# A change to a kernel

A Trainium2 kernel in raw Bass. Each change is traced through the code before it is run; then its result is given, and at the end why.

## The inputs

From the reference program:

~~~python
kernel_name = 'mk_audio_tower_d2_tok_audfeat1024_r4_3ebbc2'
~~~

The reference program's inputs, by name, type and shape:

~~~text
x: float32 [64, 375, 256]
L0_tok_conv_w: float32 [256, 256, 2]
L0_tok_conv_b: float32 [256]
L0_tok_ln_gamma: float32 [256]
L0_tok_ln_beta: float32 [256]
L0_attn_qkv_proj: float32 [768, 256]
L0_attn_qkv_bias: float32 [768]
L0_attn_out_proj: float32 [256, 256]
L0_attn_out_bias: float32 [256]
L0_ffn_w_gate: float32 [704, 256]
L0_ffn_w_up: float32 [704, 256]
L0_ffn_w_down: float32 [256, 704]
L1_attn_omega: float32 [64, 64]
L1_attn_wq: float32 [1024, 256]
L1_attn_wk: float32 [1024, 256]
L1_attn_wv: float32 [1024, 256]
L1_attn_wo: float32 [256, 1024]
L1_attn_bo: float32 [256]
L1_ffn_ln_gamma: float32 [256]
L1_ffn_ln_beta: float32 [256]
L1_ffn_fc1_q: int32 [256, 1024]
L1_ffn_fc1_scales: float32 [2, 1024]
L1_ffn_fc1_bias: float32 [1024]
L1_ffn_fc2_q: int32 [1024, 256]
L1_ffn_fc2_scales: float32 [8, 256]
L1_ffn_fc2_bias: float32 [256]
~~~

## The kernel

This version passes the check below. Parts that the changes do not touch are left out, as marked.

~~~python
import numpy as np
from contextlib import ExitStack
import concourse.bass as bass
from concourse import mybir
fp32 = mybir.dt.float32
fp32r = mybir.dt.float32r
int32 = mybir.dt.int32
ALU = mybir.AluOpType
ACT = mybir.ActivationFunctionType
AX = mybir.AxisListType
BATCH, SEQ, DM = 64, 375, 256
TOK = (SEQ + 1) // 2
EPS = 1e-5
KC = DM // 128
# ... lines 15 to 17 left out
F0 = 704
GW = F0 // 2
BLOCK = 16
F0C = [(c * 128, min(128, F0 - c * 128)) for c in range((F0 + 127) // 128)]
GROUPS = (F0 + 127) // 128
# ... lines 23 to 38 left out
NT = QT * 128
# ... lines 40 to 47 left out
def wait_for(eng, sem, count, last, per=1):
    if isinstance(count, int):
        count = min(count, last)
        if count <= 0:
            return
    eng.wait_ge(sem, count * per)
class Steps:
    def __init__(self, eng, sem, tile, per):
        self.eng, self.sem, self.base, self.n, self.per = eng, sem, tile * per, 0, per
    def add(self, instruction):
        instruction.then_inc(self.sem, 1)
        self.n += 1
    def wait(self):
        self.eng.wait_ge(self.sem, self.base + self.n)
# ... lines 62 to 64 left out
    def end(self):
        assert self.n == self.per, (self.n, self.per)
# ... lines 67 to 81 stand in the diff
                             small[:rows, k, :nb].unsqueeze(2).broadcast_to([rows, nb, BLOCK]), ALU.mult)
def fp4_round2(dve, st, v, m, out):
    st.add(dve.scalar_tensor_tensor(v, m, MAGIC, v, ALU.max, ALU.subtract))
    st.wait()
    st.add(dve.scalar_tensor_tensor(out, m, MAGIC, v, ALU.max, ALU.subtract))
# ... lines 87 to 102 left out
def row_bc(ap, rows):
    return ap.rearrange("(a n) -> a n", a=1).broadcast_to([rows, ap.shape[0]])
def layer0(nc, x, conv_w, conv_b, tok_g, tok_b, qkv_w, q_b, k_b, v_b, out_w, out_b, gate_w, up_w, down_w,
           h2_dram, ident, eps, exponent, w1, w1_loaded, wq, wk, wv, wo):
    with ExitStack() as ctx:
        def sb(name, shape, dt=fp32):
            return ctx.enter_context(nc.sbuf_tensor(name, shape, dt))
        def sem(name):
            return ctx.enter_context(nc.semaphore(name))
        conv_sb = sb("conv_sb", [128, 2 * KC, DM])
# ... lines 113 to 124 stand in the diff
        ln1 = sb("ln1", [128, DM])
        ln1T = sb("ln1T", [128, KC, 128])
# ... lines 127 to 137 left out
        ln2 = sb("ln2", [128, DM])
        xq = sb("xq", [128, DM])
        xqT = sb("xqT_hi", [128, KC, 128], fp32r), sb("xqT_lo", [128, KC, 128], fp32r)
# ... lines 141 to 147 stand in the diff
        binade_x, small_x = sb("binade_x", [128, DM]), sb("small_x", [128, 3, DM // BLOCK])
        stats, moments, rstd = sb("stats", [128, 3, 6]), sb("moments", [128, 3, 2]), sb("rstd", [128, 3, 1])
        nbias = sb("nbias", [128, 3, 1])
        psum = [ctx.enter_context(nc.psum_tensor(f"bank{i}", [128, 512], fp32)) for i in range(2)]
        tp, cv = psum
        sc = ctx.enter_context(nc.psum_tensor("sc", [128, 2, 512], fp32))
        pt = ctx.enter_context(nc.psum_tensor("pt", [128, 2, 512], fp32))
# ... lines 155 to 160 stand in the diff
        wraw = {"gate": sb("graw", [128, GROUPS, DM]), "up": sb("uraw", [128, GROUPS, DM]), "down": sb("draw", [128, KC, F0])}
        wflat = {n: t[:].rearrange("p j k -> p (j k)") for n, t in wraw.items()}
        width = {"gate": GROUPS * DM, "up": GROUPS * DM, "down": KC * F0}
        wsmall_t = {n: sb(f"{n}_small", [128, 3, width[n] // BLOCK]) for n in wraw}
# ... lines 165 to 176 stand in the diff
        def exists(t, lag):
            return not isinstance(t, int) or 0 <= t - lag < TILES
        def wait(eng, name, count, per=1):
            wait_for(eng, S[name], count, TILES, per)
        def wait_step(eng, name, tile, per, k):
            if isinstance(tile, int) and not 0 <= tile < TILES:
# ... lines 183 to 185 left out
        def bank_free(eng, t, prior, others):
            for name, tile, per, k in prior + (others if isinstance(t, int) else []):
                wait_step(eng, name, tile, per, k)
        def wait_stored(eng, name, t, par):
            if not isinstance(t, int) or t >= 0:
# ... lines 191 to 201 left out
                slot(t, t % 2)
        with nc.Block() as block:
# ... lines 204 to 210 stand in the diff
                    wait(sp, "h2_ready", w + 1)
                    for j in range(2):
                        dst = h2_dram[:, bass.ds(2 * w + j, 1), :].rearrange("b a d -> b (a d)")
                        sp.dma_start(dst, h2[par][64 * j:64 * j + 64, :]).then_inc(S[f"h2_stored{par}"], 16)
# ... lines 215 to 219 left out
                def weights(t):
                    if t == 0:
                        sp.dma_start(conv_sb[:], conv_w.rearrange("(c p) n -> p c n", p=128)).then_inc(wconv, 16)
                        load(0, 0)
                        for n, src in (("gate", gate_w), ("up", up_w)):
                            rows = 128 * (GROUPS - 1)
                            sp.dma_start(wraw[n][:, 0:GROUPS - 1, :], src[0:rows, :].rearrange("(j p) k -> p j k", p=128))\
                                .then_inc(W[n]["loaded"], 16)
                            sp.dma_start(wraw[n][0:LAST, GROUPS - 1, :], src[rows:F0, :]).then_inc(W[n]["loaded"], 16)
                            if n == "gate":
                                for dst, v in ((convb_bc, conv_b), (tokg_bc, tok_g), (tokb_bc, tok_b)):
                                    sp.dma_start(dst[:], row_bc(v, 128)).then_inc(wsmall, 16)
                                for dst, v in ((qb_col, q_b), (kb_col, k_b), (vb_col, v_b)):
                                    sp.dma_start(dst[:], v).then_inc(wsmall, 16)
                                for dst, v in ((q_sb, qkv_w[0]), (k_sb, qkv_w[1]), (v_sb, qkv_w[2])):
                                    sp.dma_start(dst[:], v.rearrange("(c p) n -> p c n", p=128)).then_inc(wqkv, 16)
                                sp.dma_start(outw_sb[:], out_w.rearrange("(c p) n -> p c n", p=128)).then_inc(wout, 16)
                                sp.dma_start(outb_bc[:], row_bc(out_b, 128)).then_inc(wout, 16)
                        sp.dma_start(wraw["down"][:], down_w.rearrange("(c p) k -> p c k", p=128)).then_inc(W["down"]["loaded"], 16)
                    if t == 5:
                        for dst, v in (("wq_sb", wq), ("wk_sb", wk), ("wv_sb", wv), ("wo_sb", wo)):
                            sp.dma_start(w1[dst][:], v.rearrange("(c p) n -> p c n", p=128)).then_inc(w1_loaded, 16)
                slots(sp, slot, weights)
                for par in range(2):
                    wait_stored(sp, "h2_stored", TILES - 2 + (TILES + par) % 2, par)
            @block.tensor
            def _(pe):
# ... lines 247 to 251 left out
                def v_product(t):
                    bank_free(pe, t, [("hh_step", t - 4, HH, HH)], [("vblk_ready", t - 2, 4, 4)])
# ... lines 254 to 258 left out
                                                 ln1T[:, c, 64 * n:64 * n + 64], v_sb[:, c, 128 * e:128 * (e + 1)],
                                                 start=c == 0, stop=c == KC - 1)
# ... lines 261 to 270 stand in the diff
                              [("attT_copied", t - 3, 1, 1), ("xqT_split", t - 4, 1, 1)])
                    wait(pe, "xq_ready", t - 2)
                    transposes(tp, [(128 * c, xq[:, 128 * c:128 * (c + 1)]) for c in range(KC)], "xq_transposed")
                def scores(t):
                    if isinstance(t, int) and t == 1:
                        pe.wait_ge(wfold, 6 + 2 * KC)
                    wait(pe, "qk_copied", t, QK)
                    wait(pe, "att_step", t - 1, ATT)
                    pe.sem_inc(S["scores_seen"], 1)
                    for c in range(KC):
                        for r in range(2):
                            for n in range(2):
                                p = slice(64 * r, 64 * r + 64)
# ... lines 284 to 291 left out
                def gate(t, r):
                    if isinstance(t, int) and t == 3 and r == 0:
                        pe.wait_ge(wlow, 8)
                    if r == 0:
                        bank_free(pe, t, [("qk_copied", t - 1, QK, QK)], [("hh_step", t - 4, HH, 3)])
# ... lines 297 to 300 left out
                def up(t, r):
                    if r == 0:
                        bank_free(pe, t, [("vblk_ready", t - 1, 4, 4)], [("hh_step", t - 4, HH, HH)])
# ... lines 304 to 306 left out
                def att_transpose(t):
                    bank_free(pe, t, [("xqT_split", t - 3, 1, 1)],
                              [("ln1T_copied", t - 1, 1, 1), ("attT_copied", t - 3, 1, 1)])
                    wait(pe, "att_step", t - 1, ATT)
                    av = att[:].rearrange("p h d -> p (h d)")
# ... lines 312 to 319 stand in the diff
                    last.then_inc(S["hq_transposed"], 1)
                def outproj(t):
                    bank_free(pe, t, [("y_step", t, YS, 1)], [("h2_ready", t - 5, 1, 1), ("h1_step", t - 3, H1S, 1)])
                    wait(pe, "attT_copied", t - 1)
                    for c in range(KC):
                        last = pe.matmul(cv[:, 0:DM], attT[:, c, :], outw_sb[:, c, :], start=c == 0, stop=c == KC - 1)
# ... lines 326 to 335 stand in the diff
                              [("xqT_split", t - 3, 1, 1), ("ln1T_copied", t - 1, 1, 1)])
                    wait(pe, "ln1_ready", t + 1)
                    transposes(tp, [(128 * c, ln1[:, 128 * c:128 * (c + 1)]) for c in range(KC)], "ln1_transposed")
# ... lines 339 to 345 stand in the diff
                                            P[:, 2 * i:2 * i + 2, :], ident[:])
                    last.then_inc(S["p_transposed"], 1)
                def qk_product(t):
                    if isinstance(t, int) and t == 0:
                        value_bias()
                        pe.wait_ge(wqkv, 16 * 3)
                    bank_free(pe, t, [("hh_step", t - 3, HH, 3)], [("qk_copied", t - 1, QK, QK)])
# ... lines 353 to 359 left out
                def pv_product(t, par):
                    wait(pe, "PT_copied", t)
# ... lines 362 to 409 left out
                def weight_rows(n, c, h):
                    for j in range(3 * h, 3 * h + 3):
                        rows = 128 if j < GROUPS - 1 else LAST
                        o = 128 * (j - 3 * h)
                        last = pe.transpose(pt[:, h, o:o + rows], wraw[n][0:rows, j, 128 * c:128 * (c + 1)],
                                            ident[0:rows, 0:rows])
                    last.then_inc(wtrans, 1)
# ... lines 417 to 423 stand in the diff
                    for c in range(KC):
                        last = pe.matmul(sc[:, 0, 0:DM], vb_wide[:, c, :], outw_sb[:, c, :], start=c == 0, stop=c == KC - 1)
                    last.then_inc(vbias, 1)
                def weight_jobs(n):
                    i = ("gate", "up").index(n)
                    pe.wait_ge(W[n]["ready"], 1)
                    pe.wait_ge(S["PT_copied"], 1)
                    for k in range(2 * KC):
                        if 4 * i + k >= 2:
                            pe.wait_ge(wlow, 4 * i + k - 1)
                        weight_rows(n, k // 2, k % 2)
                def down_jobs():
                    pe.wait_ge(W["down"]["ready"], 1)
                    pe.wait_ge(S["PT_copied"], 3)
# ... lines 438 to 444 stand in the diff
                        last.then_inc(wtrans, 1)
                slots(pe, slot, weights)
            @block.scalar
            def _(act):
                def copy(dst, src, done):
                    act.activation(dst, src, ACT.Copy).then_inc(S[done], 1)
# ... lines 451 to 464 left out
                def h1_copy(t, par):
                    wait_step(act, "h1_step", t - 3, H1S, 1)
                    wait(act, "h2_ready", t - 4)
                    copy(h1b[par][:], h1[par][:], "h1b_ready")
                def v_copy(t, par):
                    wait(act, "v_done", t)
                    wait(act, "pv_done", t - 2)
                    for e in range(2):
                        p = slice(64 * e, 64 * e + 64)
                        for n in range(2):
                            c = e * (D0 + 1)
                            copy(vblk[par][p, :, n, c:c + D0],
# ... lines 477 to 484 left out
                def att_copy(t):
                    wait(act, "att_transposed", t - 1)
                    wait(act, "outproj_done", t - 2)
                    copy(attT[:], tp[:, 0:256], "attT_copied")
                def exponentials(t):
                    wait(act, "shift_step", t, SHIFT)
                    act.activation(P[:], P[:], ACT.Exp, scale=SCALE0).then_inc(S["probs_ready"], 1)
# ... lines 492 to 499 stand in the diff
                    copy(ln1T[:], tp[:, 0:256], "ln1T_copied")
                    if isinstance(t, int) and t == 0:
                        weight_magnitude("gate")
                def probs_copy(t):
                    wait(act, "p_transposed", t)
                    wait(act, "pv_done", t - 1)
                    copy(PT[:].rearrange("p i t -> p (i t)"), pt[:].rearrange("p a b -> p (a b)"), "PT_copied")
                def xq_magnitude(t):
                    wait_step(act, "xq_step", t - 2, XQ, XM)
                    magnitude(binade_x[:], ln2[:], "xabs_ready")
                def hq_magnitude(t):
                    wait(act, "hv_ready", t - 2)
                    wait(act, "hqb_step", t - 3, ROUND2_OPS)
                    magnitude(binade[:], hh[:], "habs_ready")
                def xq_copy(t):
                    wait(act, "xq_transposed", t - 2)
                    wait(act, "up_done", t - 3, 2)
                    copy(xqT[0][:], tp[:, 0:256].rearrange("p (c t) -> p c t", c=KC), "xqT_copied")
                def normalize(dst, src, k, done):
                    act.activation(dst, src, ACT.Identity, bias=nbias[:, k, :], scale=rstd[:, k, :]).then_inc(S[done], 1)
                def ln0_normalize(t):
                    wait(act, "rs0", t + 1, 4)
                    wait(act, "gb_step", t, 3)
                    wait(act, "ln1_ready", t)
                    normalize(h0[:], y0[:], 0, "ln0")
                def ln1_normalize(t):
                    wait(act, "rs1", t + 1, 4)
                    wait(act, "ln1_transposed", t)
                    normalize(ln1[:], h0[:], 1, "ln1_ready")
                def ln2_normalize(t, par):
# ... lines 530 to 540 stand in the diff
                        down_copy()
                    if exists(t, 3):
# ... lines 543 to 553 left out
                    if isinstance(t, int) and t == 2:
                        weight_high("up")
                    if exists(t, 0):
# ... lines 557 to 572 stand in the diff
                    if isinstance(t, int) and t == 0:
                        weight_magnitude("up")
                    if isinstance(t, int) and t == 2:
                        weight_magnitude("down")
                def weight_magnitude(n):
                    act.wait_ge(W[n]["scaled"], 1)
# ... lines 579 to 584 stand in the diff
                    return slice(384 * h, min(F0, 384 * (h + 1)))
                def weight_high(n):
                    i = ("gate", "up").index(n)
                    for k in range(2 * KC):
# ... lines 589 to 591 left out
                        copy_weight((gate_w0, up_w0)[i][0][:, c, w], pt[:, h, 0:w.stop - w.start])
                def down_copy():
                    for c in range(KC):
                        k = slice(128 * c, 128 * (c + 1))
                        for h in range(2):
# ... lines 597 to 604 stand in the diff
            @block.vector
            def _(dve):
                def row_statistics(st, k, src):
                    st.wait()
                    st.add(dve.bn_stats(stats[:, k, :], src))
                def row_moments(st, k):
                    st.wait_alone(S["stats_seen"])
                    st.add(dve.bn_aggr(moments[:, k, :], stats[:, k, :]))
                    st.end()
                def hq_round(z):
                    wait(dve, "habs_ready", z + 1)
                    wait(dve, "hq_transposed", z)
                    st = Steps(dve, S["hqb_step"], z, ROUND2_OPS)
                    fp4_round2(dve, st, hh[:], binade[:], hq[:])
                    st.end()
                def conv_read(t):
                    wait(dve, "conv_done", t + 1)
                    wait(dve, "ln0", t)
                    st = Steps(dve, S["y_step"], t, YS)
# ... lines 624 to 638 left out
                def glu_gate(z, r):
                    wait_step(dve, "tanh_done", z, 2, r + 1)
                    if r == 0:
                        wait(dve, "hqb_step", z, ROUND2_OPS)
# ... lines 643 to 649 left out
                def hq_scales(z):
                    wait(dve, "hq_ready", z)
                    wait(dve, "hh_step", z + 1, HH)
                    st = Steps(dve, S["hqa_step"], z, SCALE_OPS)
                    fp4_scales(dve, st, hh[:], small, 128, F0, gain=2.0)
                    st.end()
                def h1_add(y, par):
                    wait(dve, "outproj_done", y + 1)
                    wait(dve, "gb_step", y + 1, 3)
                    wait(dve, "h1b_ready", y - 1)
                    st = Steps(dve, S["h1_step"], y, H1S)
                    st.add(dve.tensor_tensor(h1[par][:], cv[:, 0:DM], h0b[par][:], ALU.add))
                    return st
                def h2_add(w, par):
                    wait(dve, "down_done", w + 1)
# ... lines 665 to 676 stand in the diff
                def xq_round(y, st):
                    wait(dve, "xabs_ready", y + 1)
                    wait(dve, "xq_transposed", y)
                    fp4_round2(dve, st, ln2[:], binade_x[:], xq[:])
                    st.end()
                def att_divide(y):
# ... lines 683 to 686 left out
                    st.add(dve.reciprocal(rden[:], o[:, :, D0]))
                    st.wait()
                    st.add(dve.tensor_tensor(att[:], o[:, :, 0:D0], rden[:].unsqueeze(2).broadcast_to([128, H0, D0]),
                                             ALU.mult))
                    st.end()
                def xq_low(t):
# ... lines 693 to 698 stand in the diff
                    n_st.add(dve.bn_stats(stats[:, 1, :], h0[:]))
                    return n_st
                def slot(t, par):
# ... lines 702 to 705 left out
                        xq_low(t)
                    if exists(t, 0):
# ... lines 708 to 723 stand in the diff
                        dve.wait_ge(vbias, 1)
                        dve.tensor_tensor(outb_bc[:], outb_bc[:], sc[:, 0, 0:DM], ALU.add).then_inc(wfold, 1)
                        weight_scales("up", 2)
                        weight_round("gate")
                    if isinstance(t, int) and t == 1:
                        dve.wait_ge(S["rs1"], 4 * 2)
# ... lines 730 to 734 left out
                    if isinstance(t, int) and t == 2:
                        weight_low("up")
                    if exists(t, 3):
                        glu_gate(t - 3, 1)
# ... lines 739 to 748 stand in the diff
                        att_divide(t - 1)
                    if isinstance(t, int) and t == 2:
# ... lines 751 to 753 left out
                def weight_scales(n, pieces):
# ... lines 755 to 757 left out
                    fp4_scales(dve, st, wflat[n], wsmall_t[n], 128, width[n])
                    st.end()
                def weight_round(n):
                    dve.wait_ge(W[n]["abs"], 1)
                    st = Steps(dve, W[n]["round"], 0, ROUND2_OPS)
                    fp4_round2(dve, st, wflat[n], wmag[n][:], wflat[n])
                    st.end()
                def weights(t):
                    if t == 0:
                        for n in ("gate", "up"):
                            dve.memset(wraw[n][LAST:128, GROUPS - 1, :], 0.0).then_inc(wpad, 1)
# ... lines 769 to 775 left out
                        dve.wait_ge(wconv, 16)
                        for kk in range(2):
# ... lines 778 to 783 stand in the diff
                        dve.tensor_tensor(rowmask[:], eighths[:, 0:4], eighths[:, 4:8], ALU.add).then_inc(wfold, 1)
                        dve.wait_ge(wfold, 5 + KC)
                        for c in range(KC):
                            dve.tensor_scalar(kb_masked[:, c, :], rowmask[:], kb_col[:, c:c + 1], None, ALU.mult)\
                                .then_inc(wfold, 1)
                        weight_scales("gate", 2)
                def weight_low(n):
                    i = ("gate", "up").index(n)
                    for k in range(2 * KC):
                        c, h = k // 2, k % 2
                        dve.wait_ge(whigh, 4 * i + k + 1)
                        w = split(h)
                        hi, lo = (x[:, c, w] for x in (gate_w0, up_w0)[i])
# ... lines 797 to 802 stand in the diff
                def rsqrt(t, k):
                    name = f"rs{k}"
                    pool.tensor_tensor(rstd[:, k, :], moments[:, k, 1:2], eps[:, 0:1], ALU.add).then_inc(S[name], 1)
                    pool.tensor_scalar(nbias[:, k, :], moments[:, k, 0:1], -1.0, None, ALU.mult).then_inc(S[name], 1)
                    pool.wait_ge(S[name], 4 * t + 1)
# ... lines 808 to 821 stand in the diff
                        wait(pool, "ln0", t + 1)
# ... lines 823 to 828 stand in the diff
                        weight_scaled("gate")
                        weight_scaled("up")
                    if isinstance(t, int) and t == 1:
# ... lines 832 to 836 left out
                    if exists(t, 3):
                        wait(pool, "hqa_step", t - 2, SCALE_OPS)
                        fp4_scaled(pool, hh[:], hh[:], small, 2, 128, F0).then_inc(S["hv_ready"], 1)
                    if exists(t, 2):
                        wait(pool, "xq_step", t - 1, XQ)
                        fp4_scaled(pool, xq[:], xq[:], small_x, 1, 128, DM).then_inc(S["xq_ready"], 1)
                def weight_scaled(n):
                    pool.wait_ge(W[n]["scales"], SCALE_OPS)
                    fp4_scaled(pool, wflat[n], wflat[n], wsmall_t[n], 2, 128, width[n]).then_inc(W[n]["scaled"], 1)
                def weight_values(n):
                    pool.wait_ge(W[n]["round"], ROUND2_OPS)
                    fp4_scaled(pool, wflat[n], wflat[n], wsmall_t[n], 1, 128, width[n]).then_inc(W[n]["ready"], 1)
                def weights(t):
                    if t == 0:
# ... lines 851 to 860 left out
                                           pattern=[[-D0, 8]], channel_multiplier=1).then_inc(wconst, 1)
# ... lines 862 to 867 stand in the diff
                        pool.wait_ge(wfold, 6 + 2 * KC)
# ... lines 869 to 871 left out
def product3(pe, out, lhs, rhs, start, stop):
    pe.matmul(out, lhs[0], rhs[1], start=start, stop=False)
    pe.matmul(out, lhs[1], rhs[0], start=False, stop=False)
    return pe.matmul(out, lhs[0], rhs[0], start=False, stop=stop)
def layer1(nc, omega, bo, ln_g, ln_b, fc1_q, fc1_s, fc1_b, fc2_q, fc2_s, fc2_b, h2_dram, out, ident, eps, exponent,
           w1, w1_memory, w1_loaded):
    GCH = SLOTS * CH
    with ExitStack() as ctx:
        def sb(name, shape, dt=fp32):
            return ctx.enter_context(nc.sbuf_tensor(name, shape, dt))
        def split(name, shape):
            return sb(name + "_hi", shape, fp32r), sb(name + "_lo", shape, fp32r)
        def sem(name):
            return ctx.enter_context(nc.semaphore(name))
# ... lines 886 to 896 left out
        cload, cconst, cstep, csplit = sem("cload"), sem("cconst"), sem("cstep"), sem("csplit")
        czero = sem("czero")
        q1_loaded, q2_loaded, s2_loaded = sem("q1_loaded"), sem("q2_loaded"), sem("s2_loaded")
        with ExitStack() as tmp:
# ... lines 901 to 905 left out
            with nc.Block() as block:
                @block.sync
                def _(sp):
                    sp.dma_start(q1[:], fc1_q.rearrange("(c p) n -> p c n", p=GROUP)).then_inc(q1_loaded, 16)
                    sp.dma_start(q2[:], fc2_q.rearrange("(c p) n -> p c n", p=GROUP)).then_inc(q2_loaded, 16)
                    sp.dma_start(w2[:].rearrange("p c n -> p (c n)"),
                                 row_bc(fc2_s.rearrange("c n -> (c n)"), 128)).then_inc(s2_loaded, 16)
                    for dst, src in ((bo_bc, bo), (lng_bc, ln_g), (lnb_bc, ln_b), (fc2b_bc, fc2_b)):
                        sp.dma_start(dst[:], row_bc(src, 128)).then_inc(cload, 16)
                    sp.dma_start(fc1b[:], fc1_b).then_inc(cload, 16)
                    sp.dma_start(fc1s[:], fc1_s).then_inc(cload, 16)
                    sp.wait_ge(cconst, 1)
                    for h in range(2):
                        p = slice(64 * h, 64 * h + 64)
                        sp.dma_start(omega2[p, p], omega).then_inc(cload, 16)
# ... lines 921 to 944 left out
                def _(act):
                    def high(dst, src):
                        act.activation(dst, src, ACT.Copy).then_inc(csplit, 1)
# ... lines 948 to 957 left out
                def _(dve):
                    def low(dst, src, hi, n):
                        dve.wait_ge(csplit, n)
                        dve.tensor_tensor(dst[:], src, hi[:].bitcast(fp32), ALU.subtract).then_inc(cstep, 1)
# ... lines 962 to 970 left out
                    dve.tensor_scalar(fc1_w[:], q1[:], -128.0, None, ALU.add).then_inc(cstep, 1)
# ... lines 972 to 975 left out
                    dve.scalar_tensor_tensor(w2[:], q2[:], -128.0, w2[:], ALU.add, ALU.mult).then_inc(cstep, 1)
# ... lines 977 to 987 left out
        xT, hT = split("xT1", [128, KC, NT]), split("hT", [128, KC, NT])
# ... lines 989 to 1002 left out
        S = {n: sem(n) for n in (
# ... lines 1004 to 1013 left out
        def wait(eng, name, slot_count, per=1):
            wait_for(eng, S[name], slot_count, SLOTS, per)
# ... lines 1016 to 1040 left out
        def run_place(table, s, c, n, par, lag=0):
# ... lines 1042 to 1049 left out
        with nc.Block() as block:
            @block.sync
            def _(sp):
                def step(s, c, par):
                    if c == 1 and has_slot(s + 1):
                        wait(sp, "xn_ready", s + 1, QT)
                        wait(sp, "h3_start", s + 1)
# ... lines 1057 to 1062 left out
                    if c == 2 and has_slot(s - 3):
                        wait(sp, "out_ready", s - 2, 8)
# ... lines 1065 to 1071 left out
                for par in range(2):
                    sp.wait_ge(S[f"out_stored{par}"], 48 * ((SLOTS + 1 - par) // 2))
            @block.tensor
            def _(pe):
                read = [[], []]
                def bank_free(i):
                    for name, count in read[i]:
                        pe.wait_ge(S[name], count)
                    read[i].clear()
                def c1_qk(s, c, g):
                    if c == 0:
                        wait(pe, "xT_lo", s + 1, KC)
# ... lines 1084 to 1099 left out
                def c3_scores(g, b):
# ... lines 1101 to 1103 left out
                    pe.sem_inc(S["scores_seen"], 1)
# ... lines 1105 to 1224 left out
            def _(act):
                def copy(dst, src, done):
                    act.activation(dst, src, ACT.Copy).then_inc(S[done], 1)
# ... lines 1228 to 1298 left out
            def _(dve):
                def low(dst, src, hi, done):
                    dve.tensor_tensor(dst, src, hi.bitcast(fp32), ALU.subtract).then_inc(S[done], 1)
# ... lines 1302 to 1330 left out
                def xn_transpose(s):
                    for k in range(KC):
                        dve.wait_ge(S["xT_hi"], s * 2 + (k + 1))
# ... lines 1334 to 1338 left out
                def add_rows(s, j, dst, ready, added):
                    if j > 0:
                        dve.wait_ge(S[added], s * 8 + 2 * j)
                    for i, q in enumerate((slice(0, 2), slice(2, 3))):
                        dve.wait_ge(S[ready], s * 8 + (2 * j + (i + 1)))
                        d = dst[:, q, :].rearrange("p q d -> p (q d)")
                        dve.tensor_tensor(d, A_flat[:, DM * q.start:DM * q.stop], d, ALU.add).then_inc(S[added], 1)
# ... lines 1346 to 1353 left out
                def fc1(s, f):
                    dve.wait_ge(S["fc1_done"], s * (2 * FC) + (2 * f + 2))
                    dve.wait_ge(S[f"pre_step{f % 2}"], s * 8 + (2 * (f // 2) + 1))
                    dve.scalar_tensor_tensor(pre[f % 2][:], A[:, 1, 0:NT], fc1s[:, FC + f:FC + f + 1], pre[f % 2][:],
                                             ALU.mult, ALU.add).then_inc(S[f"pre_step{f % 2}"], 1)
                def fc1_y(s, f):
                    dve.wait_ge(S["tanh_done"], s * FC + (f + 1))
                    y = tanh_y[f % 2][:]
                    dve.scalar_tensor_tensor(y, y, 1.0, pre[f % 2][:], ALU.add, ALU.mult).then_inc(S["y_ready"], 1)
                def statistics(s, k, src, name):
# ... lines 1364 to 1366 left out
                    st.wait_alone(S["stats_seen"])
# ... lines 1368 to 1370 left out
                def normalize(s, k, dst, src, name):
                    for q in range(QT):
                        dve.tensor_scalar(dst[:, q, :], src[:, q, :], moments[:, k, q, 0:1], rstd[:, k, q:q + 1],
                                          ALU.subtract, ALU.mult).then_inc(S[name], 1)
# ... lines 1375 to 1414 left out
            def _(pool):
                def rsqrt(s, k, name):
                    pool.tensor_tensor(rstd[:, k, :], moments[:, k, :, 1], eps[:, 0:QT], ALU.add).then_inc(S[name], 1)
# ... lines 1418 to 1421 left out
                def fc1_lo(s, f):
                    pool.wait_ge(S["y_hi"], s * FC + (f + 1))
                    pool.tensor_tensor(yT[1][:, f % RING, :], tanh_y[f % 2][:], yT[0][:, f % RING, :].bitcast(fp32),
                                       ALU.subtract).then_inc(S["y_lo"], 1)
                def slot_work(s, c, par):
                    if c == 0 and has_slot(s - 2):
# ... lines 1428 to 1430 left out
                        pool.tensor_tensor(x4[:], x4[:], bc(lnb_bc), ALU.add).then_inc(S["h5_gb"], 1)
                    if c == 1 and has_slot(s):
# ... lines 1433 to 1435 left out
                        pool.tensor_tensor(h3[par][:], hx[:], bc(bo_bc), ALU.add).then_inc(S["h3_start"], 1)
                    if c == 2 and has_slot(s - 2):
                        r = res[par]
                        pool.wait_ge(S["res_step"], (s - 2) * 2 + 1)
                        pool.tensor_tensor(r[:], r[:], bc(fc2b_bc), ALU.add).then_inc(S["res_step"], 1)
# ... lines 1441 to 1448 left out
                    if c == 7 and has_slot(s - 1):
# ... lines 1450 to 1455 left out
                        pool.tensor_tensor(r[:], h3[1 - par][:], x4[:], ALU.add).then_inc(S["res_step"], 1)
                def step(s, c, par):
# ... lines 1458 to 1460 left out
                    if has_chunk(g):
                        wait_g(pool, "sq_hi", g + 1)
                        pool.tensor_tensor(sqs[1][:], sq[:], sqs[0][:].bitcast(fp32), ALU.subtract).then_inc(S["sq_lo"], 1)
# ... lines 1464 to 1506 left out
~~~

## The check

Each version is built for the chip and then run in the instruction-level simulator with its race detector on. The run must end, and the outputs must be finite and agree with the reference within bounds. A version can fail by a data race, a semaphore race, a deadlock, NaN or inf, wrong values, a read of memory that it has not written, or a refusal by the build. The simulator fills memory that was never written with NaN and refuses most reads of bytes that still belong to an earlier tile.

## Change 1, to the kernel above

~~~diff
--- before.py
+++ after.py
@@ -67,15 +67,19 @@
 def blocks(ap):
     return ap.rearrange("p (b k) -> p b k", k=BLOCK)
 SCALE_OPS, ROUND2_OPS = 4, 2
-def fp4_scales(dve, st, x, small, rows, width, gain=1.0):
+def fp4_amax(dve, st, x, small, rows, width):
+    st.add(dve.tensor_reduce(small[:rows, 0, :width // BLOCK], blocks(x), AX.X, ALU.max, apply_absolute_value=True))
+def fp4_inverse(dve, st, small, rows, width, gain=1.0):
     amax, scale, inv = (small[:rows, k, :width // BLOCK] for k in range(3))
-    st.add(dve.tensor_reduce(amax, blocks(x), AX.X, ALU.max, apply_absolute_value=True))
     st.wait()
     st.add(dve.tensor_scalar(scale, amax, 1.0 / (6.0 * gain), 1e-12, ALU.mult, ALU.max))
     st.wait()
     st.add(dve.tensor_scalar(inv, scale, gain * NUDGE, None, ALU.mult))
     st.wait()
     st.add(dve.reciprocal(inv, inv))
+def fp4_scales(dve, st, x, small, rows, width, gain=1.0):
+    fp4_amax(dve, st, x, small, rows, width)
+    fp4_inverse(dve, st, small, rows, width, gain)
 def fp4_scaled(eng, out, x, small, k, rows, width):
     nb = width // BLOCK
     return eng.tensor_tensor(blocks(out), blocks(x),
@@ -113,12 +117,14 @@
         q_sb, k_sb, v_sb = (sb(n, [128, KC, DM]) for n in ("q_sb", "k_sb", "v_sb"))
         outw_sb = sb("outw_sb", [128, KC, DM])
         gate_w0, up_w0 = (tuple(sb(f"{n}_{p}", [128, KC, F0], fp32r) for p in ("hi", "lo")) for n in ("gate", "up"))
-        down_sb = sb("down_sb", [128, len(F0C), DM])
+        down_w0 = tuple(sb(f"down_{p}", [128, len(F0C), DM], fp32r) for p in ("hi", "lo"))
         convb_bc, tokg_bc, tokb_bc, outb_bc = (sb(n, [128, DM]) for n in ("convb_bc", "tokg_bc", "tokb_bc", "outb_bc"))
         qb_col, kb_col, vb_col = (sb(n, [128, KC]) for n in ("qb_col", "kb_col", "vb_col"))
         vb_wide = sb("vb_wide", [128, KC, 128])
         eighths, rowmask, kb_masked = sb("eighths", [128, 8]), sb("rowmask", [128, 4]), sb("kb_masked", [128, KC, 4])
+        conv_w0 = tuple(sb(f"conv_{p}", [128, 2 * KC, DM], fp32r) for p in ("hi", "lo"))
         xT = [sb(f"xT{i}", [128, 2 * KC, 128]) for i in range(2)]
+        xTs = sb("xT_hi", [128, 2 * KC, 128], fp32r), sb("xT_lo", [128, 2 * KC, 128], fp32r)
         y0 = sb("y0", [128, DM])
         h0 = sb("h0", [128, DM])
         h0b = [sb(f"h0b{i}", [128, DM]) for i in range(2)]
@@ -141,7 +147,7 @@
         tanh_g = sb("tanh_g", [128, GW])
         hh = sb("hh", [128, F0])
         hq = sb("hq", [128, F0])
-        hqT = sb("hqT", [128, len(F0C), 128])
+        hqT = tuple(sb(f"hqT_{p}", [128, len(F0C), 128], fp32r) for p in ("hi", "lo"))
         h2 = [sb(f"h2_{i}", [128, DM]) for i in range(2)]
         binade = sb("binade", [128, F0])
         small = sb("small", [128, 3, 128])
@@ -155,6 +161,7 @@
         gu = ctx.enter_context(nc.psum_tensor("gu", [128, 2, 512], fp32))
         wconv, wsmall, wqkv, wout = sem("wconv"), sem("wsmall"), sem("wqkv"), sem("wout")
         wconst, vones, wfold, vbias = sem("wconst"), sem("vones"), sem("wfold"), sem("vbias")
+        wconv_hi, wconv_lo = sem("wconv_hi"), sem("wconv_lo")
         wpad, wtrans, whigh, wlow, wdown = sem("wpad"), sem("wtrans"), sem("whigh"), sem("wlow"), sem("wdown")
         W = {n: {k: sem(f"{n}_{k}") for k in ("loaded", "scales", "scaled", "abs", "round", "ready")}
              for n in ("gate", "up", "down")}
@@ -165,12 +172,12 @@
         wmag = {n: sb(f"{n}_mag", [128, width[n]]) for n in wraw}
         LAST = F0 - 128 * (GROUPS - 1)
         S = {n: sem(n) for n in (
-            "stats_seen", "scores_seen", "rs0", "rs1", "rs2", "x_loaded0", "x_loaded1", "conv_done", "y_step", "ln0", "gb_step", "st1",
+            "stats_seen", "scores_seen", "rs0", "rs1", "rs2", "x_loaded0", "x_loaded1", "x_high", "x_low", "conv_done", "y_step", "ln0", "gb_step", "st1",
             "ln1_ready", "ln1_transposed", "ln1T_copied", "qk_done", "v_done", "qk_copied", "vblk_ready",
             "scores_done", "shift_step", "probs_ready", "p_transposed", "PT_copied", "pv_done", "att_step",
             "att_transposed", "attT_copied", "outproj_done", "h1_step", "h1b_ready", "ln2_ready", "xq_step", "xabs_ready", "xq_ready",
             "xq_transposed", "xqT_copied", "xqT_split", "gate_done", "up_done", "tanh_done", "hh_step", "hqa_step", "hv_ready", "habs_ready", "hqb_step",
-            "hq_ready", "hq_transposed", "hqT_copied", "down_done", "h2_ready", "h2_stored0", "h2_stored1")}
+            "hq_ready", "hq_transposed", "hqT_copied", "hqT_split", "down_done", "h2_ready", "h2_stored0", "h2_stored1")}
         QK, YS, H1S, ST1, HH, SHIFT, ATT = KC + 4 * KC, 3, 3, 2, 4, 2, 2
         XM = SCALE_OPS + 1
         XQ = XM + ROUND2_OPS
@@ -204,7 +211,7 @@
             @block.sync
             def _(sp):
                 def load(t, par):
-                    wait(sp, "conv_done", t - 1)
+                    wait(sp, "x_low", t - 1)
                     sp.dma_start(xT[par][:].rearrange("p c t -> p (c t)"), x[bass.ds(t * 128, 128), :])\
                         .then_inc(S[f"x_loaded{par}"], 16)
                 def store(w, par):
@@ -261,10 +268,10 @@
                     last.then_inc(S["v_done"], 1)
                 def conv(t, par):
                     bank_free(pe, t, [("h2_ready", t - 5, 1, 1)], [("h1_step", t - 3, H1S, 1), ("y_step", t - 1, YS, 1)])
-                    pe.wait_ge(S[f"x_loaded{par}"], t * 8 + (16 - 8 * par))
+                    wait(pe, "x_low", t + 1)
                     for c in range(2 * KC):
-                        last = pe.matmul(cv[:, 0:DM], xT[par][:, c, :], conv_sb[:, c, :], start=c == 0,
-                                         stop=c == 2 * KC - 1)
+                        last = product3(pe, cv[:, 0:DM], [x[:, c, :] for x in xTs], [w[:, c, :] for w in conv_w0],
+                                        c == 0, c == 2 * KC - 1)
                     last.then_inc(S["conv_done"], 1)
                 def xq_transpose(t):
                     bank_free(pe, t, [("ln1T_copied", t - 1, 1, 1)],
@@ -312,8 +319,8 @@
                     transposes(tp, [(128 * c, av[:, 128 * c:128 * (c + 1)]) for c in range(KC)], "att_transposed")
                 def hq_transpose(t):
                     if isinstance(t, int) and t == 4:
-                        pe.wait_ge(wdown, 6)
-                    bank_free(pe, t, [("PT_copied", t - 2, 1, 1)], [("hqT_copied", t - 5, 2, 2)])
+                        pe.wait_ge(wlow, 8 + 6)
+                    bank_free(pe, t, [("PT_copied", t - 2, 1, 1)], [("hqT_split", t - 5, 2, 2)])
                     wait(pe, "hq_ready", t - 3)
                     for f, (o, w) in enumerate(F0C):
                         last = pe.transpose(pt[0:w, f // 4, 128 * (f % 4):128 * (f % 4 + 1)], hq[:, o:o + w], ident[:])
@@ -326,10 +333,10 @@
                     last.then_inc(S["outproj_done"], 1)
                 def down(t):
                     bank_free(pe, t, [("h1_step", t - 2, H1S, 1)], [("y_step", t, YS, 1), ("h2_ready", t - 5, 1, 1)])
-                    wait(pe, "hqT_copied", t - 3, 2)
+                    wait(pe, "hqT_split", t - 3, 2)
                     for f, (o, w) in enumerate(F0C):
-                        last = pe.matmul(cv[:, 0:DM], hqT[0:w, f, :], down_sb[0:w, f, :], start=f == 0,
-                                         stop=f == len(F0C) - 1)
+                        last = product3(pe, cv[:, 0:DM], [x[0:w, f, :] for x in hqT], [x[0:w, f, :] for x in down_w0],
+                                        f == 0, f == len(F0C) - 1)
                     last.then_inc(S["down_done"], 1)
                 def ln1_transpose(t):
                     bank_free(pe, t, [("attT_copied", t - 2, 1, 1)],
@@ -339,7 +346,7 @@
                 def p_transpose(t):
                     if isinstance(t, int) and t == 2:
                         pe.wait_ge(wlow, 8)
-                    bank_free(pe, t, [("hqT_copied", t - 4, 2, 2)], [("PT_copied", t - 2, 1, 1)])
+                    bank_free(pe, t, [("hqT_split", t - 4, 2, 2)], [("PT_copied", t - 2, 1, 1)])
                     wait(pe, "probs_ready", t)
                     for i in range(PAIRS):
                         last = pe.transpose(pt[:, i // 4, 128 * (i % 4):128 * (i % 4 + 1)],
@@ -417,7 +424,7 @@
                 def weights(t):
                     if t == 0:
                         pe.wait_ge(vones, 8)
-                        pe.wait_ge(wfold, 4)
+                        pe.wait_ge(wconv_lo, 1)
                 def value_bias():
                     pe.wait_ge(wfold, 4 + KC)
                     pe.wait_ge(wout, 32)
@@ -438,7 +445,7 @@
                     for k in range(2 * KC):
                         c, h = k // 2, k % 2
                         if k >= 2:
-                            pe.wait_ge(wdown, 2 * c - 1 if h == 0 else 3 * c)
+                            pe.wait_ge(wlow, 8 + (2 * c - 1 if h == 0 else 3 * c))
                         for f, (b, w) in list(enumerate(F0C))[3 * h:3 * h + 3]:
                             last = pe.transpose(pt[0:w, h, 128 * (f - 3 * h):128 * (f - 3 * h + 1)],
                                                 wraw["down"][:, c, b:b + w], ident[:])
@@ -492,8 +499,9 @@
                 def hq_copy(t):
                     wait(act, "hq_transposed", t - 3)
                     wait(act, "down_done", t - 4)
-                    copy(hqT[:, 0:5, :], pt[:].rearrange("p a b -> p (a b)")[:, 0:640], "hqT_copied")
-                    copy(hqT[0:64, 5, :], pt[0:64, 1, 128:256], "hqT_copied")
+                    copy(hqT[0][:, 0:5, :], pt[:].rearrange("p a b -> p (a b)")[:, 0:640].rearrange("p (f t) -> p f t", t=128),
+                         "hqT_copied")
+                    copy(hqT[0][0:64, 5, :], pt[0:64, 1, 128:256], "hqT_copied")
                 def ln1_copy(t):
                     wait(act, "ln1_transposed", t + 1)
                     wait(act, "v_done", t)
@@ -530,11 +538,19 @@
                     wait(act, "rs2", t - 1, 4)
                     wait(act, "xq_step", t - 2, XQ)
                     normalize(ln2[:], h1[par][:], 2, "ln2_ready")
+                def x_copy(t, par):
+                    act.wait_ge(S[f"x_loaded{par}"], t * 8 + (16 - 8 * par))
+                    wait(act, "conv_done", t)
+                    copy(xTs[0][:], xT[par][:], "x_high")
                 def slot(t, par):
                     if exists(t, 3):
                         xq_copy(t)
                     if exists(t, 1):
                         v_copy(t, 1 - par)
+                    if exists(t, 3):
+                        h1_copy(t, 1 - par)
+                    if exists(t, -1):
+                        x_copy(t + 1, 1 - par)
                     if isinstance(t, int) and t == 2:
                         weight_high("gate")
                     if isinstance(t, int) and t == 4:
@@ -557,16 +573,14 @@
                         ln1_normalize(t)
                     if exists(t, 2):
                         ln2_normalize(t, par)
-                    if exists(t, 3):
-                        h1_copy(t, 1 - par)
                     if exists(t, 0):
                         ln1_copy(t)
                     if exists(t, 1):
                         probs_copy(t)
+                    if exists(t, 3):
+                        hq_magnitude(t)
                     if exists(t, 2):
                         xq_magnitude(t)
-                    if exists(t, 3):
-                        hq_magnitude(t)
                     if exists(t, 0):
                         k_copy(t)
                         q_copy(t)
@@ -579,6 +593,9 @@
                     act.activation(wmag[n][:], wflat[n], ACT.Abs, scale=SLOPE).then_inc(W[n]["abs"], 1)
                 def weights(t):
                     if t == 0:
+                        x_copy(0, 0)
+                        act.wait_ge(wfold, 4)
+                        act.activation(conv_w0[0][:], conv_sb[:], ACT.Copy).then_inc(wconv_hi, 1)
                         act.wait_ge(wsmall, 16 * 6)
                         act.wait_ge(wfold, 5 + 2 * KC)
                 def split(h):
@@ -597,8 +614,8 @@
                             act.wait_ge(wtrans, 8 + 2 * c + h + 1)
                             o = pt[:, h, 0:384].rearrange("p (f k) -> p f k", k=128)
                             n = 3 - h
-                            act.activation(down_sb[:, 3 * h:3 * h + n, k], o[:, 0:n, :], ACT.Copy).then_inc(wdown, 1)
-                        act.activation(down_sb[0:LAST, 5, k], o[0:LAST, 2, :], ACT.Copy).then_inc(wdown, 1)
+                            act.activation(down_w0[0][:, 3 * h:3 * h + n, k], o[:, 0:n, :], ACT.Copy).then_inc(wdown, 1)
+                        act.activation(down_w0[0][0:LAST, 5, k], o[0:LAST, 2, :], ACT.Copy).then_inc(wdown, 1)
                 def copy_weight(dst, src):
                     act.activation(dst, src, ACT.Copy).then_inc(whigh, 1)
                 slots(act, slot, weights)
@@ -665,12 +682,14 @@
                     wait(dve, "h1b_ready", w + 1)
                     wait_stored(dve, "h2_stored", w - 2, par)
                     dve.tensor_tensor(h2[par][:], cv[:, 0:DM], h1b[par][:], ALU.add).then_inc(S["h2_ready"], 1)
-                def xq_scales(y):
+                def xq_amax(y):
                     wait(dve, "xq_ready", y)
                     wait(dve, "ln2_ready", y + 1)
                     st = Steps(dve, S["xq_step"], y, XQ)
-                    fp4_scales(dve, st, ln2[:], small_x, 128, DM)
+                    fp4_amax(dve, st, ln2[:], small_x, 128, DM)
                     return st
+                def xq_scales(st):
+                    fp4_inverse(dve, st, small_x, 128, DM)
                 def xq_scaled(st):
                     st.wait()
                     st.add(fp4_scaled(dve, ln2[:], ln2[:], small_x, 2, 128, DM))
@@ -693,6 +712,13 @@
                     wait(dve, "xqT_copied", t - 2)
                     dve.tensor_tensor(xqT[1][:], tp[:, 0:256].rearrange("p (c t) -> p c t", c=KC), xqT[0][:].bitcast(fp32),
                                       ALU.subtract).then_inc(S["xqT_split"], 1)
+                def hq_low(t):
+                    wait(dve, "hqT_copied", t - 3, 2)
+                    dve.tensor_tensor(hqT[1][:, 0:5, :],
+                                      pt[:].rearrange("p a b -> p (a b)")[:, 0:640].rearrange("p (f t) -> p f t", t=128),
+                                      hqT[0][:, 0:5, :].bitcast(fp32), ALU.subtract).then_inc(S["hqT_split"], 1)
+                    dve.tensor_tensor(hqT[1][0:64, 5, :], pt[0:64, 1, 128:256], hqT[0][0:64, 5, :].bitcast(fp32),
+                                      ALU.subtract).then_inc(S["hqT_split"], 1)
                 def ln0_statistics(t):
                     n_st = Steps(dve, S["st1"], t, ST1)
                     wait_step(dve, "gb_step", t, 3, 2)
@@ -708,16 +734,21 @@
                         row_moments(y_st, 0)
                     if isinstance(t, int) and t == 2:
                         weight_low("gate")
+                    if isinstance(t, int) and t == 4:
+                        down_low()
                     if exists(t, 1):
                         s_st = score_max(t - 1)
                         score_shift(t - 1, s_st)
                     if exists(t, 3):
                         glu_gate(t - 3, 0)
                         glu_up(t - 3, 0)
+                    if exists(t, 4):
+                        hq_low(t)
+                    if exists(t, 0):
+                        n_st = ln0_statistics(t)
                     if exists(t, 2):
                         h_st = h1_add(t - 2, par)
                     if exists(t, 0):
-                        n_st = ln0_statistics(t)
                         row_moments(n_st, 1)
                     if isinstance(t, int) and t == 0:
                         dve.wait_ge(wout, 32)
@@ -739,10 +770,12 @@
                         glu_up(t - 3, 1)
                         hq_scales(t - 3)
                     if exists(t, 2):
-                        x_st = xq_scales(t - 2)
-                        xq_scaled(x_st)
+                        x_st = xq_amax(t - 2)
                     if exists(t, 4):
                         h2_add(t - 4, par)
+                    if exists(t, 2):
+                        xq_scales(x_st)
+                        xq_scaled(x_st)
                     if exists(t, 2):
                         xq_round(t - 2, x_st)
                     if exists(t, 1):
@@ -778,6 +811,10 @@
                             for c in range(KC):
                                 w = conv_sb[:, kk * KC + c, c * 128:(c + 1) * 128]
                                 dve.scalar_tensor_tensor(w, ident[:], 0.5, w, ALU.mult, ALU.add).then_inc(wfold, 1)
+                        dve.wait_ge(wfold, 4)
+                        dve.wait_ge(wconv_hi, 1)
+                        dve.tensor_tensor(conv_w0[1][:], conv_sb[:], conv_w0[0][:].bitcast(fp32), ALU.subtract)\
+                            .then_inc(wconv_lo, 1)
                         dve.wait_ge(wsmall, 16 * 6)
                         for c in range(KC):
                             dve.tensor_copy(vb_wide[:, c, :], vb_col[:, c:c + 1].broadcast_to([128, 128])).then_inc(wfold, 1)
@@ -797,6 +834,14 @@
                         dve.tensor_tensor(lo, pt[:, h, 0:w.stop - w.start], hi.bitcast(fp32), ALU.subtract).then_inc(wlow, 1)
                 def split(h):
                     return slice(384 * h, min(F0, 384 * (h + 1)))
+                def down_low():
+                    for c in range(KC):
+                        k = slice(128 * c, 128 * (c + 1))
+                        for h, p, g, count in ((0, 128, slice(0, 3), 1), (1, 128, slice(3, 5), 3), (1, LAST, slice(5, 6), 3)):
+                            dve.wait_ge(wdown, 3 * c + count)
+                            hi, lo = (x[0:p, g, k] for x in down_w0)
+                            o = pt[0:p, h, 0:384].rearrange("p (f k) -> p f k", k=128)[:, g.start - 3 * h:g.stop - 3 * h, :]
+                            dve.tensor_tensor(lo, o, hi.bitcast(fp32), ALU.subtract).then_inc(wlow, 1)
                 slots(dve, slot, weights)
             @block.gpsimd
             def _(pool):
@@ -808,14 +853,18 @@
                     pool.tensor_tensor(rstd[:, k, :], rstd[:, k, :], exponent[:, 0:1], ALU.pow).then_inc(S[name], 1)
                     pool.wait_ge(S[name], 4 * t + 3)
                     pool.tensor_tensor(nbias[:, k, :], nbias[:, k, :], rstd[:, k, :], ALU.mult).then_inc(S[name], 1)
+                def x_low(t, par):
+                    wait(pool, "x_high", t + 1)
+                    pool.tensor_tensor(xTs[1][:], xT[par][:], xTs[0][:].bitcast(fp32), ALU.subtract)\
+                        .then_inc(S["x_low"], 1)
                 def slot(t, par):
+                    if exists(t, 4):
+                        wait(pool, "hqb_step", t - 3, ROUND2_OPS)
+                        fp4_scaled(pool, hq[:], hq[:], small, 1, 128, F0).then_inc(S["hq_ready"], 1)
                     if exists(t, 1):
                         pool.wait_ge(S["gb_step"], 3 * (t - 1) + 2)
                         wait_step(pool, "h1_step", t - 3, H1S, 1)
                         pool.tensor_tensor(h0b[1 - par][:], h0[:], outb_bc[:], ALU.add).then_inc(S["gb_step"], 1)
-                    if exists(t, 4):
-                        wait(pool, "hqb_step", t - 3, ROUND2_OPS)
-                        fp4_scaled(pool, hq[:], hq[:], small, 1, 128, F0).then_inc(S["hq_ready"], 1)
                     if exists(t, 0):
                         wait(pool, "y_step", t + 1, YS)
                         rsqrt(t, 0)
@@ -823,6 +872,9 @@
                         pool.tensor_tensor(h0[:], h0[:], tokg_bc[:], ALU.mult).then_inc(S["gb_step"], 1)
                         pool.wait_ge(S["gb_step"], 3 * t + 1)
                         pool.tensor_tensor(h0[:], h0[:], tokb_bc[:], ALU.add).then_inc(S["gb_step"], 1)
+                    if exists(t, -1):
+                        x_low(t + 1, 1 - par)
+                    if exists(t, 0):
                         wait(pool, "st1", t + 1, ST1)
                         rsqrt(t, 1)
                     if isinstance(t, int) and t == 0:
@@ -862,6 +914,7 @@
                         pool.wait_ge(wconst, 8)
                         pool.affine_select(out=eighths[:], in_=eighths[:], compare_op=ALU.is_ge, fill=0.0,
                                            base=D0 - 1, pattern=[[D0, 8]], channel_multiplier=-1).then_inc(wconst, 1)
+                        x_low(0, 0)
                         pool.wait_ge(wsmall, 16 * 6)
                     if t == 1:
                         weight_values("gate")
~~~

### Trace

1. Hunks in order.
- `fp4_scales` is split into `fp4_amax` and `fp4_inverse`.
- `down_sb` becomes the fp32r pair `down_w0`; `conv_w0` and `xTs` are new pairs; `hqT` becomes a pair.
- New semaphores: `wconv_hi`, `wconv_lo`, `x_high`, `x_low`, `hqT_split`.
- SP `load` waits on `x_low` instead of `conv_done`.
- PE `conv` and `down` use `product3` into `cv`; `hq_transpose`, `p_transpose`, `down_jobs` and `weights` wait on `wlow`, `hqT_split`, `wconv_lo`.
- ACT: `hq_copy` writes `hqT[0]`; `x_copy` is new; `h1_copy` moves early; `hq_magnitude` moves before `xq_magnitude`; `conv_w0[0]` and `down_w0[0]` are written.
- DVE: `xq_amax`/`xq_scales` split around `h2_add`; `hq_low`, `down_low`, `conv_w0[1]` are new; `ln0_statistics` moves before `h1_add`.
- Pool: `x_low` is new; the `hq` scaling moves first.

2. SBUF space, bytes per partition. Growth: `down` pair +6144, `conv_w0` +8192, `xTs` +4096, `hqT` +3072, total 21504. Printed large tensors after the change: gate/up pairs 4×5632 = 22528, `wraw` 17920, `wmag` 17920, `wsmall_t` 3360, q/k/v/out 8192, `conv_sb` 4096, the four new pairs 30720, `xT` 4096, four broadcasts 4096, `hh`/`hq`/`binade` 8448, `xqT` 2048, rows of width DM about 10000. That is near 130 KiB. Lines 127 to 137 and `w1` are left out, so the total cannot be formed; the printed large tensors leave about 78 KiB. The five semaphores are few against the 256 on the core, of which some are reserved.

3. The fp4 split. The adds are still reduce, scale, inv, reciprocal: 4 = `SCALE_OPS`. `fp4_inverse` opens with `st.wait()`, so `amax` is complete before use. `h2_add` between the halves increments `h2_ready` and leaves the `xq_step` count alone.

4. `xT[par]` and its load. Readers are now `x_copy` (ACT) and `x_low` (Pool). `load(2, 0)` waits `x_low >= 1`, the Pool read of tile 0, which itself waited `x_high >= 1`, the ACT read. Both readers are done before the overwrite. `x_copy` waits `t * 8 + 16 - 8 * par`: t=0 gives 16, t=1 gives 16 on `x_loaded1`, t=2 gives 32 on `x_loaded0`, which fits one load of 16 per tile of that parity. In which slot SP issues `load(t+1)` is in lines 215 to 219, left out.

5. `xTs`, single-buffered. `x_copy(t)` overwrites `xTs[0]` after `conv_done >= t`, so conv(t−1) has finished; conv(t−1) waited `x_low >= t`, so Pool's read of `xTs[0]` for tile t−1 is finished too. `x_low(t)` overwrites `xTs[1]` after `x_high >= t+1`, which follows `conv_done >= t`. conv(t) waits `x_low >= t+1`. First trip: `x_copy(0, 0)` and `x_low(0, 0)` stand in the `weights` blocks. Last trip: `exists(t, -1)` is false at t = TILES−1, so there are TILES increments in all. The chain is closed.

6. Can `x_copy(t+1)` early in ACT slot t block? Besides its load, it needs conv(t): `x_low(t)` from Pool slot t−1, `h2_ready >= t-4` from DVE slot t−1, `h1_step` of tile t−3 and `y_step` of tile t−1 from DVE slot t−1. All that conv(t) needs here lie in earlier slots. Pool's `x_low(t+1)` in slot t needs only that copy. The PE work ahead of conv(t) in its slot is in left-out lines.

7. `h1_copy(t)` moved early. It waits for `h1_step` tile t−3 step 1 (`h1_add(t-3)`, DVE slot t−1) and `h2_ready >= t-4` (`h2_add(t-5)`, DVE slot t−1, the last reader of that `h1b` parity). Its waits travel with it and refer to the previous slot. `ln2_normalize(t, par)` reads `h1[par]`, the other parity.

8. Conv weights. DVE folds `conv_sb` in four steps on `wfold`. ACT waits `wfold >= 4` and writes `conv_w0[0]`. DVE waits `wfold >= 4` and `wconv_hi >= 1`, then writes `conv_w0[1]`; PE waits `wconv_lo >= 1`. Could a later `wfold` increment fill the count of 4? The next ones (`vb_wide`) come after the DVE wait on `wconv_hi`, so only the four folds can. ACT's `x_copy(0, 0)` ahead of it needs only `load(0, 0)`, issued in SP `weights(0)`.

9. `down_low` counts. ACT increments `wdown` per c: h0 → 3c+1, h1 → 3c+2, tail → 3c+3. DVE waits 1, 3, 3 for c=0 and 4, 6, 6 for c=1, giving `wlow` 9..14 after the 8 of gate/up. For bank 1 DVE waits until both ACT reads finish; the Trainium skill, "PSUM — Partial Sum Buffer", counts ScalarE-read with VectorE-read on one bank as a collision, and the count 3 excludes it. For bank 0, ACT's next read (k=2) needs `wtrans >= 11`, which needs PE's k=2, gated by `wlow >= 8+1`. k=3 waits `wlow >= 8+3`, after both DVE reads of bank 1. Slices: h=1, g=3:5 gives `o[:, 0:2]`; g=5:6 gives `o[0:64, 2:3]`, as written by transposes f=3,4,5. `hq_transpose(4)` waits 14.

10. Deadlock in slot 4? `down_low` sits in DVE slot 4 after `conv_read(4)`/`row_moments`. It needs `down_copy` in ACT slot 4, preceded by `xq_copy`, `v_copy`, `h1_copy`, `x_copy(5)`, which needs conv(4), also needed by `conv_read(4)`. If PE issues `down_jobs` before conv(4), k=2 waits on `wlow >= 9` from a DVE that waits on conv(4), and ACT's `x_copy(5)` blocks likewise. The call site of `down_jobs` is left out (lines 362 to 409); the printed lines neither show nor exclude this order. `weight_low("gate")` at t=2 has the same position after `conv_read(2)` with `wlow` gating PE in `weight_jobs`, which shows PE's slot places conv ahead of the gate jobs; for `down_jobs` that remains unseen.

11. `hq_low(t)`. It waits `hqT_copied >= 2(t-3)`, both ACT reads of `pt` for tile t−4, so no shared bank read with `hq_copy`. The next PE write to `pt`, `p_transpose(t)`, waits `hqT_split` tile t−4 step 2, and `probs_copy(t)` follows `p_transposed`. `hqT[1]` overwrite against `down(t-1)`: `hq_copy` waited `down_done >= t-4`, and DVE inherits that order. `hqT[0]` overwrite in slot t+1 follows `down(t)`, which waited `hqT_split >= 2(t-3)`. Chunk 5 is written and read on partitions 0:64 only. Blocking: `hq_copy(t)` needs `hq_transpose(t)`, needing `hq_ready` from the head of Pool slot t, which needs `hq_round(t-4)`; its DVE position is left out, but `habs_ready` for it comes from ACT slot t−1.

12. Moves on DVE and Pool. `ln0_statistics(t)` waits `gb_step` step 2 of tile t; Pool reaches it after the `h0b` write and `ln0`. `h1_add(t-2)` now follows it, and of DVE's steps the `h0b` write waits only for `h1_step` tile t−3, from the prior slot. Does `row_moments(n_st, 1)` lose its order? `st.wait_alone` names the step itself; its body is left out. The `hq` scaling and the `h0b` write on Pool share no buffer. `hq_magnitude(t)` needs `hv_ready` from Pool slot t, after `hq_scales(t-3)`, which on DVE precedes `xq_amax`; the new ACT order matches that order.

13. Operands and values. Pool's `x_low` touches SBUF only, writing fp32r in the form of `fc1_lo`. Each DVE subtract has at most one PSUM input. `product3` has `start` on the first of 12 or 18 matmuls into one bank, and drops only lo×lo, a second-order term.

14. Weighing. No certain fault is found. The riskiest new access is DVE's read of `pt` in `hq_low` and `down_low`, closed by the `hqT_copied`/`wdown` waits and the `hqT_split`/`wlow` gates on PE. Open points are the slot-4 order of step 10 and the space total. The forecast is a pass.

Verdict before the run: it passes the check (chance of passing: 62 in 100).

### Result

The version passed the check. It also gave the right result on a Trainium2 chip.

## Why change 1 passed

A near version failed with a data race:

~~~text
PsumBankConflict: PSUM bank conflict (core 0): DVE READ(pt) and the earlier Activation READ(pt) both use PSUM bank 5, partitions 0-31, and nothing orders them: the earlier instruction is Activation instruction #108 and engine DVE is only synchronized with Activation instructions through #107.
Prior Instruction I-2433 : ACT Activation out=[dt.float32r@down_hi_set+1280:[[1536, 64], [1, 128]]] in=[dt.float32@pt_set+768:[[1024, 64], [1, 128]], 0, 1, 0] func=ActivationFunctionType.Copy  update:S[wdown]++1
[cut]
~~~

From that version to this one:

~~~diff
--- before.py
+++ after.py
@@ -838,5 +838,5 @@
                     for c in range(KC):
                         k = slice(128 * c, 128 * (c + 1))
-                        for h, p, g, count in ((0, 128, slice(0, 3), 1), (1, 128, slice(3, 5), 2), (1, LAST, slice(5, 6), 3)):
+                        for h, p, g, count in ((0, 128, slice(0, 3), 1), (1, 128, slice(3, 5), 3), (1, LAST, slice(5, 6), 3)):
                             dve.wait_ge(wdown, 3 * c + count)
                             hi, lo = (x[0:p, g, k] for x in down_w0)
~~~

The closest point was DVE's new read of `pt` in `down_low`, while ACT's `down_copy` reads the same banks. The Trainium skill, "PSUM — Partial Sum Buffer", states the rule: two engines on one bank and 32-partition quadrant at once collide, read against read included, even on disjoint columns.

For each `c`, ACT increments `wdown` three times: bank `h=0` gives 3c+1, the first read of bank `h=1` gives 3c+2, and the tail `o[0:LAST, 2, :]` of that same bank gives 3c+3. The tuple `(1, 128, slice(3, 5), 3)` makes `dve.wait_ge(wdown, 3 * c + count)` hold DVE until both ACT reads of the bank have finished.

The near version had count 2. DVE then read `o[:, 0:2, :]` of that bank while the tail copy was unordered. The message names this pair: DVE READ(pt) against Activation READ(pt), bank 5, partitions 0-31. Its prior instruction I-2433 reads `pt_set+768` = 512 + 256 on 64 partitions and writes `down_hi_set+1280` = 5 × 256, so it is the `c=0` tail copy. DVE was synchronized through #107, one short of #108. By the skill page that overlap can raise `PSUM_COLLISION` on a chip (not run). This version also gave the right result on a chip.

The trace in hindsight. Step 9 decided it: it counted `wdown` as 3c+1, 3c+2, 3c+3, the DVE waits as 1, 3, 3 and 4, 6, 6, and named the count 3 as what excludes the shared-bank read. The near version failed exactly there. 

Steps 2, 4, 6, 10, 11 and 12 rested partly on left-out lines and said so. Step 10's claim that PE places conv ahead of the gate jobs was an inference from the passing code. The result settles the two open doubts: the build found space for the 21504 added bytes, and slot 4 did not deadlock.

To carry over. When a change adds a DVE read of a PSUM bank that ACT also reads in several instructions, check that the wait count covers every ACT read of that bank and quadrant that is not itself gated behind the DVE read, not only the read of the matching columns. Check also that ACT's next read of the bank is gated behind the DVE read.
